# A change to a kernel

A Trainium2 kernel in Tile for eight cores. Each change is traced through the code before it is run; then its result is given, and at the end why.

## The inputs

From the reference program:

~~~python
kernel_name = 'mk_adj_resnorm_d4_adj_r2_5aefa1'
~~~

The reference program's inputs, by name, type and shape, before any split over the cores:

~~~text
x: bfloat16 [64, 128, 256]
adj: bfloat16 [64, 128, 128]
L0_gnn_W1: bfloat16 [512, 256]
L0_gnn_b1: bfloat16 [512]
L0_gnn_gamma: bfloat16 [512]
L0_gnn_beta: bfloat16 [512]
L0_gnn_W2: bfloat16 [256, 512]
L0_gnn_b2: bfloat16 [256]
L1_gnn_W_qk: bfloat16 [128, 256]
L1_gnn_W_v: bfloat16 [256, 256]
L2_gnn_Wv: bfloat16 [256, 256]
L2_gnn_bv: bfloat16 [256]
L2_gnn_aw: bfloat16 [512, 1]
L2_gnn_ab: bfloat16 [1]
L2_gnn_Wk: bfloat16 [3, 256, 256]
L2_gnn_bk: bfloat16 [3, 256]
L3_gnn_w: bfloat16 [256, 256]
L3_gnn_a: bfloat16 [256]
~~~

## The kernel

This version passes the check below. Lines that stand in the diff are not repeated here, as marked.

~~~python
import concourse.bass as bass
import concourse.tile as tile
from concourse import mybir
from concourse.libnrt import (
    PhysicalAddress,
    get_dma_mask_from_physical,
    logical_to_physical_core_id,
)
from concourse.masks import make_identity
from concourse.replica_groups import CoreAddress
BF = mybir.dt.bfloat16
F16 = mybir.dt.float16
F32 = mybir.dt.float32
ALU = mybir.AluOpType
ACT = mybir.ActivationFunctionType
AX = mybir.AxisListType
EIGHT = ("core_a", "core_b", "hbm")
NG = 8
PAIRS = 4
D = 256
EPS = 1e-5
def input_shard_spec():
    return {"x": (EIGHT, None, None), "adj": (EIGHT, None, None)}
def _route_to_rank0(arm):
    node = arm.pa.node_id
    base = arm.logical - arm.logical % 8
    me = arm.pa.phys
    peer = logical_to_physical_core_id(base, node)
    addr = CoreAddress.from_physical(peer)
    return addr.pnc, addr.rid, get_dma_mask_from_physical(me, peer)
def kernel(tc, ins, outs):
    nc = tc.nc
    out = outs[0]
    V, S, G, T = nc.vector, nc.scalar, nc.gpsimd, nc.tensor
    import contextlib
    with contextlib.ExitStack() as st:
        cpool = st.enter_context(tc.sbuf_pool(name="const", bufs=1))
        gpool = st.enter_context(tc.sbuf_pool(name="graphs", bufs=1))
        wk = st.enter_context(tc.sbuf_pool(name="work", bufs=4))
        sm = st.enter_context(tc.sbuf_pool(name="small", bufs=8))
        ps = st.enter_context(tc.psum_pool(name="ps", bufs=8))
        def bank(shape, dt=F32):
            return ps.tile(shape, dt, tag="ps", name="ps")
        adj = gpool.tile([128, NG, 128], BF, name="adj")
        x = gpool.tile([128, NG, D], BF, name="x")
        adj_d = ins["adj"][:, :, :].rearrange("g c e -> c g e")
        x_d = ins["x"][:, :, :].rearrange("g c d -> c g d")
        w1 = cpool.tile([128, 4, 256], BF, name="w1")
# ... lines 49 to 164 stand in the diff
            for i, b in enumerate(blocks):
# ... lines 166 to 210 stand in the diff
            for j, m in enumerate((wv2, w3)):
                transpose_into(vT[:, j, :, :].rearrange("p a b -> p (a b)"),
                               [m[:, k, o * 128:(o + 1) * 128] for o in range(2) for k in range(2)], idb, BF, scopy)
            yield
            for j in range(3):
                pu = bank([128, 2, 128])
                for k in range(2):
# ... lines 218 to 260 stand in the diff
                for i in range(2):
                    T.transpose(p[:, k, i, :], src[:, i, k * 128:(k + 1) * 128], idh[:])
            t = wk.tile([128, 2, 2, 128], F16, name=name)
            scopy(t[:].rearrange("p a b c -> p (a b c)"), p[:].rearrange("p a b c -> p (a b c)"))
            return t
        def layers(pr_):
# ... lines 267 to 319 stand in the diff
            qk = wk.tile([128, 2, 128], F16, name="qk")
            b = bank([128, 512])
            for i in range(2):
                for k in range(2):
                    T.matmul(b[:, i * 128:(i + 1) * 128], lhsT=xT[:, k, i, :], rhs=wqkv[:, k, 0:128],
                             start=k == 0, stop=k == 1)
            scopy(flat(qk[:]), b[:, 0:256])
            yield
# ... lines 328 to 376 stand in the diff
            S.activation(flat(e2[:]), b[:, 0:256], ACT.Exp, bias=cb[:, 1:2], scale=0.2)
            y2 = wk.tile([128, 2, 256], F16, name="y2")
            yp = bank([128, 2, 256])
            for i in range(2):
                for k in range(2):
                    T.matmul(yp[:, i, :], lhsT=xT[:, k, i, :], rhs=wkk[:, 2, k, :], start=k == 0, stop=k == 1)
            yield
            V.tensor_tensor(e1[:], e1[:], e2[:], op=ALU.max)
            al = wk.tile([128, 2, 128], BF, name="al")
            V.tensor_tensor(al[:], e1[:], adjT[:, gs, :], op=ALU.mult)
            scopy(y2[:], yp[:])
            yield
# ... lines 389 to 401 stand in the diff
            y1 = wk.tile([128, 2, 256], F16, name="y1")
            yp = bank([128, 2, 256])
            for i in range(2):
                for k in range(2):
                    T.matmul(yp[:, i, :], lhsT=xT[:, k, i, :], rhs=wkk[:, 1, k, :], start=k == 0, stop=False)
                T.matmul(yp[:, i, :], lhsT=tr[:, i, :], rhs=y2[:, i, :], start=False, stop=True)
            scopy(y1[:], yp[:])
# ... lines 409 to 433 stand in the diff
            e2 = wk.tile([128, 2, 128], BF, name="e2")
            S.activation(e1[:], th[:], ACT.Exp, scale=8.0)
            S.activation(e2[:], th[:], ACT.Exp, scale=0.8)
            xw = wk.tile([128, 2, 256], F16, name="xw")
# ... lines 438 to 444 stand in the diff
            V.tensor_tensor(al[:], e1[:], adjT[:, gs, :], op=ALU.mult)
            scopy(xw[:], yp[:])
            yield
            z = wk.tile([128, 2, 256], F16, name="z")
# ... lines 449 to 468 stand in the diff
            try:
                next(gen)
# ... lines 471 to 498 stand in the diff
~~~

## The check

Each version is built for the chip and then run in the instruction-level simulator with its race detector on. The run must end, and the outputs must be finite and agree with the reference within bounds. A version can fail by a data race, a semaphore race, a deadlock, NaN or inf, wrong values, a read of memory that it has not written, or a refusal by the build. The simulator fills memory that was never written with NaN and refuses most reads of bytes that still belong to an earlier tile. Tile gives a tile its slot at its first write; tiles of one tag take their slots in the order in which the code first writes them, while other ready work may be reordered; a deadlock over slots is found when the kernel is built.

## Change 1, to the kernel above

~~~diff
--- before.py
+++ after.py
@@ -49,116 +49,109 @@
         w2 = cpool.tile([128, 2, 512], BF, name="w2")
         gcol = cpool.tile([128, 4], BF, name="gcol")
         bcol = cpool.tile([128, 4], BF, name="bcol")
+        b1c = cpool.tile([128, 4], BF, name="b1c")
+        b2bc = cpool.tile([128, 256], BF, name="b2bc")
         wqk = cpool.tile([128, 256], BF, name="wqk")
         wv1 = cpool.tile([128, 2, 256], BF, name="wv1")
         wv2 = cpool.tile([128, 2, 256], BF, name="wv2")
         bvc = cpool.tile([128, 2], BF, name="bvc")
         awc = cpool.tile([128, 4], BF, name="awc")
-        ab = cpool.tile([1, 1], BF, name="ab")
+        ab = cpool.tile([128, 1], BF, name="ab")
         wkk = cpool.tile([128, 3, 2, 256], BF, name="wkk")
-        bk = cpool.tile([3, 256], BF, name="bk")
+        bk = cpool.tile([128, 256], BF, name="bk")
         w3 = cpool.tile([128, 2, 256], BF, name="w3")
         a3c = cpool.tile([128, 2], BF, name="a3c")
-        b1 = cpool.tile([1, 512], BF, name="b1")
-        bias2 = cpool.tile([2, 256], F16, name="bias2")
-        b2s = cpool.tile([2, 256], BF, name="b2s")
         def col(name, n):
             ap = ins[name][:] if len(ins[name].shape) == 1 else ins[name][:, :].rearrange("a b -> (a b)")
             return ap.rearrange("(k p) -> p k", p=128)
-        nc.sync.dma_start(out=adj[:, 0:4, :], in_=adj_d[:, 0:4, :])
-        nc.scalar.dma_start(out=adj[:, 4:8, :], in_=adj_d[:, 4:8, :])
-        nc.sync.dma_start(out=x[:, 0:4, :], in_=x_d[:, 0:4, :])
-        nc.scalar.dma_start(out=w1[:], in_=ins["L0_gnn_W1"][:, :].rearrange("(k p) d -> p k d", p=128))
-        nc.sync.dma_start(out=b1[:], in_=ins["L0_gnn_b1"][:].rearrange("(o n) -> o n", o=1))
+        def row(name, n):
+            return ins[name][:].rearrange("(o n) -> o n", o=1).broadcast_to((128, n))
+        for q in range(PAIRS):
+            (nc.sync, nc.scalar)[q % 2].dma_start(out=adj[:, 2 * q:2 * q + 2, :], in_=adj_d[:, 2 * q:2 * q + 2, :])
+            if q == 1:
+                nc.sync.dma_start(out=x[:, 0:2, :], in_=x_d[:, 0:2, :])
+                nc.scalar.dma_start(out=w1[:], in_=ins["L0_gnn_W1"][:, :].rearrange("(k p) d -> p k d", p=128))
         nc.sync.dma_start(out=w2[:], in_=ins["L0_gnn_W2"][:, :].rearrange("(k p) h -> p k h", p=128))
-        nc.sync.dma_start(out=x[:, 4:8, :], in_=x_d[:, 4:8, :])
+        nc.sync.dma_start(out=b1c[:], in_=col("L0_gnn_b1", 512))
         nc.sync.dma_start(out=gcol[:], in_=col("L0_gnn_gamma", 512))
         nc.sync.dma_start(out=bcol[:], in_=col("L0_gnn_beta", 512))
-        nc.sync.dma_start(out=b2s[:], in_=ins["L0_gnn_b2"][:].rearrange("(o n) -> o n", o=1).broadcast_to((2, 256)))
+        nc.sync.dma_start(out=b2bc[:], in_=row("L0_gnn_b2", 256))
+        nc.sync.dma_start(out=x[:, 2:4, :], in_=x_d[:, 2:4, :])
         nc.sync.dma_start(out=wqk[:], in_=ins["L1_gnn_W_qk"][:, :])
         nc.sync.dma_start(out=wv1[:], in_=ins["L1_gnn_W_v"][:, :].rearrange("(k p) d -> p k d", p=128))
+        nc.sync.dma_start(out=x[:, 4:8, :], in_=x_d[:, 4:8, :])
         nc.sync.dma_start(out=wv2[:], in_=ins["L2_gnn_Wv"][:, :].rearrange("(k p) d -> p k d", p=128))
         nc.sync.dma_start(out=awc[:], in_=col("L2_gnn_aw", 512))
         nc.sync.dma_start(out=bvc[:], in_=col("L2_gnn_bv", 256))
-        nc.sync.dma_start(out=ab[:], in_=ins["L2_gnn_ab"][:].rearrange("(o n) -> o n", o=1))
-        nc.sync.dma_start(out=wkk[:], in_=ins["L2_gnn_Wk"][:, :, :].rearrange("l (k p) o -> p l k o", p=128))
-        nc.sync.dma_start(out=bk[:], in_=ins["L2_gnn_bk"][:, :])
+        nc.sync.dma_start(out=ab[:], in_=row("L2_gnn_ab", 1))
         nc.sync.dma_start(out=w3[:], in_=ins["L3_gnn_w"][:, :].rearrange("(k p) o -> p k o", p=128))
         nc.sync.dma_start(out=a3c[:], in_=col("L3_gnn_a", 256))
+        nc.sync.dma_start(out=wkk[:], in_=ins["L2_gnn_Wk"][:, :, :].rearrange("l (k p) o -> p l k o", p=128))
+        V.memset(bk[:], 0.0)
+        nc.sync.dma_start(out=bk[0:3, :], in_=ins["L2_gnn_bk"][:, :])
+        psp = nc.sync.partition_id()
         idb = cpool.tile([128, 128], BF, name="idb")
         idh = cpool.tile([128, 128], F16, name="idh")
         idf = cpool.tile([128, 128], F32, name="idf")
-        id2 = cpool.tile([128, 128], BF, name="id2")
+        id2 = cpool.tile([128, 128], F16, name="id2")
         ones = cpool.tile([128, 128], BF, name="ones")
         onesf = cpool.tile([128, 128], F32, name="onesf")
         mhalf = cpool.tile([128, 8], F32, name="mhalf")
-        rowl = gpool.tile([2, NG * 128], F16, name="rowl")
         make_identity(nc, idf[:])
         V.tensor_copy(idb[:], idf[:])
         V.tensor_copy(idh[:], idf[:])
         V.tensor_scalar(id2[:], idf[:], 2.0, None, op0=ALU.mult)
-        G.memset(ones[:], 1.0)
-        G.memset(onesf[:], 1.0)
-        G.memset(mhalf[:], -0.5)
-        G.memset(rowl[:], 1.0)
+        V.memset(ones[:], 1.0)
+        V.memset(onesf[:], 1.0)
+        V.memset(mhalf[:], -0.5)
         def flat(t):
             return t.rearrange("p a b -> p (a b)")
         def scopy(o, i):
             S.copy(o, i)
+        def spread(c):
+            return c.broadcast_to((128, 128))
         vcopy = V.tensor_copy
         adjT = gpool.tile([128, NG, 128], BF, name="adjT")
         hT = gpool.tile([128, NG, 128], BF, name="hT")
         hN = gpool.tile([128, NG, 128], BF, name="hN")
         pT = gpool.tile([128, NG, 128], BF, name="pT")
-        bd = gpool.tile([128, 2, NG], F32, name="bd")
         ra = gpool.tile([128, NG], F32, name="ra")
         def adjacency(q):
-            gs = slice(4 * q, 4 * q + 4)
-            pa = bank([128, 4, 128], BF)
-            for i in range(4):
-                T.transpose(pa[:, i, :], adj[:, 4 * q + i, :], idb[:])
+            gs = slice(2 * q, 2 * q + 2)
+            pa = bank([128, 2, 128], BF)
+            for i in range(2):
+                T.transpose(pa[:, i, :], adj[:, 2 * q + i, :], idb[:])
             V.tensor_scalar(hN[:, gs, :], adj[:, gs, :], 0.0, None, op0=ALU.not_equal)
             V.tensor_scalar(hT[:, gs, :], pa[:], 0.0, None, op0=ALU.not_equal)
             scopy(adjT[:, gs, :], pa[:])
             yield
-            pd = bank([128, 3, 4])
-            for i in range(4):
-                g = 4 * q + i
-                T.matmul(pd[:, 0, i:i + 1], lhsT=hN[:, g, :], rhs=ones[:, 0:1], start=True, stop=True)
-                T.matmul(pd[:, 1, i:i + 1], lhsT=hT[:, g, :], rhs=adjT[:, g, 0:1], start=True, stop=True)
-                T.matmul(pd[:, 2, i:i + 1], lhsT=adjT[:, g, :], rhs=ones[:, 0:1], start=True, stop=True)
-            gt = sm.tile([128, 2, 4], F32, name="gt")
-            sf = sm.tile([128, 2, 4], F32, name="sf")
-            V.tensor_scalar(sf[:], pd[:, 0:2, :], 1e-37, None, op0=ALU.max)
-            V.tensor_scalar(gt[:], pd[:, 0:2, :], 0.0, None, op0=ALU.is_gt)
+            pd = bank([128, 512])
+            pdv = pd[:, 256:262].rearrange("p (a b) -> p a b", a=3)
+            for i in range(2):
+                g = 2 * q + i
+                T.matmul(pd[:, 256 + i:257 + i], lhsT=hN[:, g, :], rhs=ones[:, 0:1], start=True, stop=True)
+                T.matmul(pd[:, 258 + i:259 + i], lhsT=hT[:, g, :], rhs=adjT[:, g, 0:1], start=True, stop=True)
+                T.matmul(pd[:, 260 + i:261 + i], lhsT=adjT[:, g, :], rhs=ones[:, 0:1], start=True, stop=True)
+            yield
+            gt = sm.tile([128, 2, 2], F32, name="gt")
+            sf = sm.tile([128, 2, 2], F32, name="sf")
+            bd = sm.tile([128, 2, 2], F32, name="bd")
+            V.tensor_scalar(sf[:], pdv[:, 0:2, :], 1e-37, None, op0=ALU.max)
+            V.tensor_scalar(gt[:], pdv[:, 0:2, :], 0.0, None, op0=ALU.is_gt)
             V.reciprocal(sf[:], sf[:])
-            V.tensor_tensor(bd[:, :, gs], sf[:], gt[:], op=ALU.mult)
-            scopy(ra[:, gs], pd[:, 2, :])
-            yield
-            hd = wk.tile([128, 4, 128], BF, name="hd", bufs=2)
-            for i in range(4):
-                g = 4 * q + i
-                V.tensor_scalar(hd[:, i, :], hN[:, g, :], bd[:, 1, g:g + 1], None, op0=ALU.mult)
-            ph = bank([128, 4, 128], BF)
-            for i in range(4):
-                T.transpose(ph[:, i, :], hd[:, i, :], idb[:])
-            yield
-            hb = wk.tile([128, 4, 128], BF, name="hb", bufs=2)
-            for i in range(4):
-                g = 4 * q + i
-                if i % 2:
-                    S.activation(hb[:, i, :], ph[:, i, :], ACT.Copy, scale=bd[:, 0, g:g + 1])
-                else:
-                    V.tensor_scalar(hb[:, i, :], ph[:, i, :], bd[:, 0, g:g + 1], None, op0=ALU.mult)
-            pp = bank([128, 4, 128])
-            for i in range(4):
-                T.matmul(pp[:, i, :], lhsT=hT[:, 4 * q + i, :], rhs=hb[:, i, :], start=True, stop=True)
-            yield
-            scopy(pT[:, gs, :], pp[:])
-            yield
-            pr = bank([1, 512])
-            T.matmul(pr[:], lhsT=ones[:, 0:1], rhs=flat(pT[:, gs, :]), start=True, stop=True)
-            scopy(rowl[0:1, 512 * q:512 * q + 512], pr[:])
+            V.tensor_tensor(bd[:], sf[:], gt[:], op=ALU.mult)
+            scopy(ra[:, gs], pdv[:, 2, :])
+            yield
+            for i in range(2):
+                T.matmul(pd[:, 128 * i:128 * i + 128], lhsT=spread(bd[:, 1, i:i + 1]), rhs=idf[:], start=True, stop=True)
+            hb = wk.tile([128, 2, 128], BF, name="hb", bufs=2)
+            for i in range(2):
+                V.scalar_tensor_tensor(hb[:, i, :], hT[:, 2 * q + i, :], bd[:, 0, i:i + 1], pd[:, 128 * i:128 * i + 128],
+                                       op0=ALU.mult, op1=ALU.mult)
+            yield
+            for i in range(2):
+                T.matmul(pd[:, 256 + 128 * i:384 + 128 * i], lhsT=hT[:, 2 * q + i, :], rhs=hb[:, i, :], start=True, stop=True)
+            scopy(flat(pT[:, gs, :]), pd[:, 256:512])
             yield
         def transpose_into(dst, blocks, ident, dt, copy):
             p = bank([128, len(blocks), 128], dt)
@@ -166,45 +159,61 @@
                 T.transpose(p[:, i, :], b, ident[:])
             copy(dst, flat(p[:]))
         w1T = cpool.tile([128, 2, 512], BF, name="w1T")
-        w2T = cpool.tile([128, 4, 256], F16, name="w2T")
+        w2T = cpool.tile([128, 4, 257], F16, name="w2T")
         w2r = cpool.tile([128, 4, 256], BF, name="w2r")
         w2g = cpool.tile([128, 4, 256], F16, name="w2g")
+        wb = cpool.tile([128, 256], F16, name="wb")
+        b1f = cpool.tile([128, 4], F32, name="b1f")
         wqkv = cpool.tile([128, 2, 384], BF, name="wqkv")
         ub = cpool.tile([128, 3, 2, 128], F16, name="ub")
         cb = cpool.tile([128, 2], F32, name="cb")
+        w3c = cpool.tile([128, 2, 256], F16, name="w3c")
+        xb = gpool.tile([128, NG, D], F16, name="xb")
         def weights1():
+            vcopy(b1f[:], b1c[:])
             for k in range(2):
                 transpose_into(w1T[:, k, :], [w1[:, h, k * 128:(k + 1) * 128] for h in range(4)], idb, BF,
                                (scopy, vcopy)[k])
             yield
         def weights2():
+            G.tensor_scalar(b2h[:], b2bc[:], 0.5, 0.0, op0=ALU.mult, op1=ALU.add)
+            G.tensor_copy(bvb[:], bcol[:].unsqueeze(2).to_broadcast((128, 4, 128)))
             for j in range(2):
                 transpose_into(flat(w2r[:, 2 * j:2 * j + 2, :]),
                                [w2[:, k, h * 128:(h + 1) * 128] for h in (2 * j, 2 * j + 1) for k in range(2)],
-                               idb, BF, vcopy)
+                               idb, BF, scopy)
             gf = cpool.tile([128, 4], F32, name="gf")
             vcopy(gf[:], gcol[:])
             yield
-            pb = bank([1, 256])
-            for h in range(4):
-                T.matmul(pb[:], lhsT=bcol[:, h:h + 1], rhs=w2r[:, h, :], start=h == 0, stop=h == 3)
-            vcopy(bias2[:], b2s[:])
-            vcopy(bias2[0:1, :], pb[:])
-            onh = cpool.tile([128, 128], F16, name="onh")
-            G.memset(onh[:], 1.0 / 512)
-            pm = bank([128, 256])
+            pm = bank([128, 2, 256])
             for h in range(4):
                 V.tensor_scalar(w2g[:, h, :], w2r[:, h, :], gf[:, h:h + 1], None, op0=ALU.mult)
-                T.matmul(pm[:], lhsT=onh[:], rhs=w2g[:, h, :], start=h == 0, stop=h == 3)
-            yield
+                T.matmul(pm[:, 0, :], lhsT=onh[:], rhs=w2g[:, h, :], start=h == 0, stop=h == 3)
             for h in range(4):
-                V.tensor_tensor(w2T[:, h, :], pm[:], w2g[:, h, :], op=ALU.subtract)
-            yield
+                T.matmul(pm[:, 1, :], lhsT=bvb[:, h, :], rhs=w2r[:, h, :], start=h == 0, stop=h == 3)
+            yield
+            for h in range(4):
+                V.tensor_tensor(w2T[:, h, 0:256], w2g[:, h, :], pm[:, 0, :], op=ALU.subtract)
+            scopy(wb[:], pm[:, 1, :])
+            yield
+        onh = cpool.tile([128, 128], F16, name="onh")
+        V.memset(onh[:], 1.0 / 512)
+        V.memset(w2T[:, :, 256:257], 1.0)
+        b2h = cpool.tile([128, 256], BF, name="b2h")
+        bvb = cpool.tile([128, 4, 128], BF, name="bvb")
         def weights3():
-            for k in range(2):
-                transpose_into(wqkv[:, k, :],
-                               [wqk[:, k * 128:(k + 1) * 128]] + [wv1[:, o, k * 128:(k + 1) * 128] for o in range(2)],
-                               idb, BF, scopy)
+            sv = sm.tile([128, 2], F32, name="sv")
+            wvr = cpool.tile([128, 2, 256], F32, name="wvr")
+            for k in range(2):
+                p = bank([128, 3, 128], BF)
+                for j, b in enumerate([wqk[:, k * 128:(k + 1) * 128]] + [wv1[:, o, k * 128:(k + 1) * 128] for o in range(2)]):
+                    T.transpose(p[:, j, :], b, idb[:])
+                scopy(wqkv[:, k, 0:128], p[:, 0, :])
+                S.activation(wvr[:, k, :], flat(p[:, 1:3, :]), ACT.Copy, accum_out=sv[:, k:k + 1])
+            yield
+            V.tensor_scalar(sv[:], sv[:], 1.0 / 256, None, op0=ALU.mult)
+            for k in range(2):
+                V.tensor_scalar(wqkv[:, k, 128:384], wvr[:, k, :], sv[:, k:k + 1], None, op0=ALU.subtract)
             yield
         def weights4():
             vT = cpool.tile([128, 2, 2, 256], BF, name="vT")
@@ -218,43 +227,35 @@
                     for o in range(2):
                         v = (awc[:, o:o + 1], awc[:, 2 + o:3 + o], a3c[:, o:o + 1])[j]
                         T.matmul(pu[:, k, :], lhsT=vT[:, j // 2, o, k * 128:(k + 1) * 128],
-                                 rhs=v.broadcast_to((128, 128)) if False else vbc[j][:, o, :], start=o == 0, stop=o == 1)
+                                 rhs=spread(v), start=o == 0, stop=o == 1)
                 scopy(ub[:, j, :, :], pu[:])
             pc = bank([128, 1])
             n = 0
             for o in range(2):
                 for j in range(2):
-                    T.matmul(pc[:], lhsT=vbc[3][:, o, :], rhs=awc[:, 2 * j + o:2 * j + o + 1], start=n == 0, stop=False)
+                    T.matmul(pc[:], lhsT=spread(bvc[:, o:o + 1]), rhs=awc[:, 2 * j + o:2 * j + o + 1],
+                             start=n == 0, stop=n == 3)
                     n += 1
-            T.matmul(pc[:], lhsT=ones[0:1, :], rhs=ab[:], start=False, stop=True)
-            vcopy(cb[:, 0:1], pc[:])
-            V.tensor_scalar(cb[:, 1:2], pc[:], 0.2, None, op0=ALU.mult)
-            yield
-        vbc = [cpool.tile([128, 2, 128], BF, name="vbc%d" % j) for j in range(4)]
-        def weights4a():
-            for j, (t, o0) in enumerate(((awc, 0), (awc, 2), (a3c, 0), (bvc, 0))):
-                for o in range(2):
-                    G.tensor_copy(vbc[j][:, o, :], t[:, o0 + o:o0 + o + 1].to_broadcast((128, 128)))
+            V.tensor_tensor(cb[:, 0:1], pc[:], ab[:], op=ALU.add)
+            V.tensor_scalar(cb[:, 1:2], cb[:, 0:1], 0.2, None, op0=ALU.mult)
+            yield
+            s3 = sm.tile([128, 2], F32, name="s3")
+            V.reduce_sum(s3[:], w3[:], axis=AX.X)
+            V.tensor_scalar(s3[:], s3[:], 1.0 / 256, None, op0=ALU.mult)
+            for k in range(2):
+                V.tensor_scalar(w3c[:, k, :], w3[:, k, :], s3[:, k:k + 1], None, op0=ALU.subtract)
             yield
         fin = gpool.tile([128, NG, D], BF, name="fin")
-        def pow_rstd(var, name="rstd"):
-            t = sm.tile([128, 2], F32, name="ve")
-            r = sm.tile([128, 2], F32, name=name)
-            G.tensor_scalar(t[:], var, EPS, None, op0=ALU.add)
-            G.tensor_tensor(r[:], t[:], mhalf[:, 0:2], op=ALU.pow)
+        def power(v):
+            r = sm.tile([128, 2], F32, name="rstd")
+            G.tensor_tensor(r[:], v, mhalf[:, 0:2], op=ALU.pow)
             return r
-        def layer_norm(dst, z):
-            bs = sm.tile([128, 2, 6], F32, name="bs")
-            mv = sm.tile([128, 2, 2], F32, name="mv")
-            for i in range(2):
-                V.bn_stats(bs[:, i, :], z[:, i, :])
-            for i in range(2):
-                V.bn_aggr(mv[:, i, :], bs[:, i, :])
-            r = pow_rstd(mv[:, :, 1])
-            yield
-            for i in range(2):
-                V.tensor_scalar(dst[:, i, :], z[:, i, :], mv[:, i, 0:1], r[:, i:i + 1],
-                                op0=ALU.subtract, op1=ALU.mult)
+        def mean_square(z):
+            sq = wk.tile([128, 2, 256], BF, name="sq", bufs=2)
+            ss = sm.tile([128, 2], F32, name="ss")
+            for i in range(2):
+                S.activation(sq[:, i, :], z[:, i, :], ACT.Square, scale=0.0625, accum_out=ss[:, i:i + 1])
+            return ss
         def transposed(src, name):
             p = bank([128, 2, 2, 128], F16)
             for k in range(2):
@@ -267,53 +268,66 @@
             g0 = 2 * pr_
             gs = slice(g0, g0 + 2)
             p = bank([128, 2, 2, 128])
-            for i in range(2):
-                for k in range(2):
-                    T.matmul(p[:, i, k, :], lhsT=x[:, g0 + i, k * 128:(k + 1) * 128], rhs=pT[:, g0 + i, :],
+            for k in range(2):
+                for i in range(2):
+                    T.matmul(p[:, k, i, :], lhsT=x[:, g0 + i, k * 128:(k + 1) * 128], rhs=pT[:, g0 + i, :],
                              start=True, stop=True)
-            pxT = wk.tile([128, 2, 2, 128], BF, name="pxT")
-            scopy(pxT[:], p[:])
-            yield
-            r = wk.tile([128, 2, 512], F16, name="r")
-            s1 = sm.tile([128, 2], F32, name="s1")
-            s2 = sm.tile([128, 2], F32, name="s2")
-            rsq = wk.tile([128, 512], BF, name="rsq", bufs=2)
-            for i in range(2):
-                p = bank([128, 512])
-                T.matmul(p[:], lhsT=ones[0:1, :], rhs=b1[:], start=True, stop=False)
-                for k in range(2):
-                    T.matmul(p[:], lhsT=pxT[:, i, k, :], rhs=w1T[:, k, :], start=False, stop=k == 1)
-                S.activation(r[:, i, :], p[:], ACT.Relu, accum_out=s1[:, i:i + 1])
-                S.activation(rsq[:], r[:, i, :], ACT.Square, accum_out=s2[:, i:i + 1])
+            pxT = wk.tile([128, 2, 256], BF, name="pxT")
+            scopy(flat(pxT[:]), p[:].rearrange("p a b c -> p (a b c)"))
+            for i in range(2):
+                G.tensor_tensor(xb[:, g0 + i, :], x[:, g0 + i, :], b2h[:], op=ALU.add)
+            yield
+            rT = wk.tile([128, 4, 256], F16, name="rT", bufs=2)
+            rq = wk.tile([128, 4, 256], BF, name="rq", bufs=2)
+            for hh in range(2):
+                p = bank([128, 2, 256])
+                for j in range(2):
+                    h = 2 * hh + j
+                    for k in range(2):
+                        T.matmul(p[:, j, :], lhsT=w1T[:, k, h * 128:(h + 1) * 128], rhs=pxT[:, k, :],
+                                 start=k == 0, stop=k == 1)
+                S.activation(rT[:, 2 * hh, :], p[:, 0, :], ACT.Relu, bias=b1f[:, 2 * hh:2 * hh + 1])
+                V.tensor_scalar(rT[:, 2 * hh + 1, :], p[:, 1, :], b1f[:, 2 * hh + 1:2 * hh + 2], 0.0, op0=ALU.add, op1=ALU.max)
+                V.tensor_tensor(rq[:, 2 * hh:2 * hh + 2, :], rT[:, 2 * hh:2 * hh + 2, :], rT[:, 2 * hh:2 * hh + 2, :], op=ALU.mult)
+                yield
+            rw = [bank([128, 512]) for i in range(2)]
+            st_ = sm.tile([128, 2, 2], F32, name="st")
+            for i in range(2):
+                for h in range(4):
+                    T.matmul(rw[i][:, 0:257], lhsT=rT[:, h, i * 128:(i + 1) * 128], rhs=w2T[:, h, :], start=h == 0, stop=h == 3)
+                for h in range(4):
+                    T.matmul(rw[i][:, 257:258], lhsT=rq[:, h, i * 128:(i + 1) * 128], rhs=ones[:, 0:1], start=h == 0, stop=h == 3)
+                V.tensor_scalar(st_[:, :, i], rw[i][:, 256:258], 1.0 / 512, None, op0=ALU.mult)
             yield
             vr = sm.tile([128, 2], F32, name="vr")
-            V.scalar_tensor_tensor(vr[:], s1[:], -1.0 / (512 * 512), s1[:], op0=ALU.mult, op1=ALU.mult)
-            V.scalar_tensor_tensor(vr[:], s2[:], 1.0 / 512, vr[:], op0=ALU.mult, op1=ALU.add)
-            rs = pow_rstd(vr[:])
-            yield
-            p2 = wk.tile([128, 2, 128], BF, name="p2")
-            for i in range(2):
-                V.tensor_scalar(p2[:, i, :], pT[:, g0 + i, :], rs[:, i:i + 1], None, op0=ALU.mult)
-            phTs = []
-            for i in range(2):
-                p = bank([128, 4, 128])
-                for h in range(4):
-                    T.matmul(p[:, h, :], lhsT=r[:, i, h * 128:(h + 1) * 128], rhs=p2[:, i, :], start=True, stop=True)
-                phT = wk.tile([128, 4, 128], F16, name="phT", bufs=8)
-                S.mul(phT[:], p[:], -1.0)
-                phTs.append(phT)
-            yield
+            V.scalar_tensor_tensor(vr[:], st_[:, 0, :], -1.0, st_[:, 0, :], op0=ALU.mult, op1=ALU.mult)
+            V.scalar_tensor_tensor(vr[:], st_[:, 1, :], EPS, vr[:], op0=ALU.add, op1=ALU.add)
+            rs = power(vr[:])
+            yield
+            t = wk.tile([128, 2, 256], F16, name="t")
+            for i in range(2):
+                V.scalar_tensor_tensor(t[:, i, :], rw[i][:, 0:256], rs[:, i:i + 1], wb[:], op0=ALU.mult, op1=ALU.add)
+            yield
+            zp = bank([128, 2, 256])
+            for i in range(2):
+                T.matmul(zp[:, i, :], lhsT=id2[:], rhs=xb[:, g0 + i, :], start=True, stop=False)
+                T.matmul(zp[:, i, :], lhsT=pT[:, g0 + i, :], rhs=t[:, i, :], start=False, stop=True)
             z = wk.tile([128, 2, 256], F16, name="z")
-            zp = bank([128, 2, 256])
-            for i in range(2):
-                T.matmul(zp[:, i, :], lhsT=id2[:], rhs=x[:, g0 + i, :], start=True, stop=False)
-                T.matmul(zp[:, i, :], lhsT=rowl[:, (g0 + i) * 128:(g0 + i + 1) * 128], rhs=bias2[:], start=False, stop=False)
-                for h in range(4):
-                    T.matmul(zp[:, i, :], lhsT=phTs[i][:, h, :], rhs=w2T[:, h, :], start=False, stop=h == 3)
             scopy(z[:], zp[:])
             yield
+            bs = sm.tile([128, 2, 6], F32, name="bs")
+            mv = sm.tile([128, 2, 2], F32, name="mv")
+            for i in range(2):
+                V.bn_stats(bs[:, i, :], z[:, i, :])
+            for i in range(2):
+                V.bn_aggr(mv[:, i, :], bs[:, i, :])
+            vr = sm.tile([128, 2], F32, name="vr")
+            V.tensor_scalar(vr[:], mv[:, :, 1], EPS, None, op0=ALU.add)
+            r = power(vr[:])
+            yield
             x1 = wk.tile([128, 2, 256], F16, name="x1")
-            yield from layer_norm(x1, z)
+            for i in range(2):
+                V.tensor_scalar(x1[:, i, :], z[:, i, :], mv[:, i, 0:1], r[:, i:i + 1], op0=ALU.subtract, op1=ALU.mult)
             yield
             xT = transposed(x1, "x1T")
             yield
@@ -328,49 +342,52 @@
             for i in range(2):
                 T.matmul(b[:, 256 + 64 * i:320 + 64 * i], lhsT=adjT[:, g0 + i, :], rhs=qk[:, i, 64:128],
                          start=True, stop=True)
-            qa = wk.tile([128, 2, 64], F32, name="qa")
+            qa = wk.tile([128, 2, 64], F32, name="qa", bufs=2)
             ww = sm.tile([128, 2], F32, name="ww")
-            V.tensor_tensor(qa[:], b[:, 256:384].rearrange("p (a b) -> p a b", a=2), qk[:, :, 0:64], op=ALU.mult)
-            V.reduce_sum(ww[:], qa[:], axis=AX.X)
-            yield
-            T.transpose(b[0:2, 384:512], ww[:], idf[:])
-            mx = sm.tile([2, 1], F32, name="mx")
-            V.reduce_max(mx[:], b[0:2, 384:512], axis=AX.X)
-            dg = sm.tile([2, 2], F32, name="dg")
-            V.tensor_scalar(dg[:], idf[0:2, 0:2], mx[:], None, op0=ALU.mult)
-            yield
-            T.matmul(b[:, 0:2], lhsT=onesf[0:2, :], rhs=dg[:], start=True, stop=True)
+            for i in range(2):
+                V.scalar_tensor_tensor(qa[:, i, :], b[:, 256 + 64 * i:320 + 64 * i], 1.0, qk[:, i, 0:64],
+                                       op0=ALU.mult, op1=ALU.mult, accum_out=ww[:, i:i + 1])
+            yield
+            for i in range(2):
+                T.matmul(b[:, 128 * i:128 * i + 128], lhsT=spread(ww[:, i:i + 1]), rhs=idf[:], start=True, stop=True)
+            vp = bank([128, 2, 256])
+            for i in range(2):
+                for k in range(2):
+                    T.matmul(vp[:, i, :], lhsT=xT[:, k, i, :], rhs=wqkv[:, k, 128:384], start=k == 0, stop=k == 1)
+            mx = sm.tile([128, 2], F32, name="mx")
+            V.reduce_max(mx[:], b[:, 0:256].rearrange("p (a b) -> p a b", a=2), axis=AX.X)
             wm = sm.tile([128, 2], F32, name="wm")
-            V.tensor_tensor(wm[:], ww[:], b[:, 0:2], op=ALU.subtract)
+            V.tensor_tensor(wm[:], ww[:], mx[:], op=ALU.subtract)
             ee = sm.tile([128, 2], F32, name="ee")
             S.activation(ee[:], wm[:], ACT.Exp, scale=0.125)
             yield
-            T.matmul(b[:, 4:6], lhsT=onesf[:], rhs=ee[:], start=True, stop=True)
+            T.matmul(b[:, 384:386], lhsT=onesf[:], rhs=ee[:], start=True, stop=True)
             rr = sm.tile([128, 2], F32, name="rr")
-            V.reciprocal(rr[:], b[:, 4:6])
+            V.reciprocal(rr[:], b[:, 384:386])
             V.tensor_tensor(rr[:], ee[:], rr[:], op=ALU.mult)
-            vp = bank([128, 2, 256])
-            for i in range(2):
-                for k in range(2):
-                    T.matmul(vp[:, i, :], lhsT=xT[:, k, i, :], rhs=wqkv[:, k, 128:384], start=k == 0, stop=k == 1)
             yield
             z = wk.tile([128, 2, 256], F16, name="z")
             for i in range(2):
                 V.scalar_tensor_tensor(z[:, i, :], vp[:, i, :], rr[:, i:i + 1], x1[:, i, :],
                                        op0=ALU.mult, op1=ALU.add)
+            ss = mean_square(z)
+            yield
+            vr = sm.tile([128, 2], F32, name="vr")
+            V.tensor_scalar(vr[:], ss[:], EPS, None, op0=ALU.add)
+            r = power(vr[:])
             yield
             x2 = wk.tile([128, 2, 256], F16, name="x2")
-            yield from layer_norm(x2, z)
+            for i in range(2):
+                V.tensor_scalar(x2[:, i, :], z[:, i, :], r[:, i:i + 1], None, op0=ALU.mult)
             yield
             xT = transposed(x2, "x2T")
             yield
             b = bank([128, 512])
-            for i in range(2):
-                o = slice(128 * i, 128 * i + 128)
-                for k in range(2):
-                    T.matmul(b[:, o], lhsT=xT[:, k, i, :], rhs=ub[:, 0, k, :], start=k == 0, stop=False)
-                for k in range(2):
-                    T.matmul(b[:, o], lhsT=ub[:, 1, k, :], rhs=xT[:, k, i, :], start=False, stop=k == 1)
+            for k in range(2):
+                T.matmul(b[:, 0:256], lhsT=ub[:, 1, k, :], rhs=flat(xT[:, k, :, :]), start=k == 0, stop=False)
+            for i in range(2):
+                for k in range(2):
+                    T.matmul(b[:, 128 * i:128 * i + 128], lhsT=xT[:, k, i, :], rhs=ub[:, 0, k, :], start=False, stop=k == 1)
             e1 = wk.tile([128, 2, 128], BF, name="e1")
             e2 = wk.tile([128, 2, 128], BF, name="e2")
             S.activation(flat(e1[:]), b[:, 0:256], ACT.Exp, bias=cb[:, 0:1])
@@ -389,13 +406,13 @@
             for i in range(2):
                 T.matmul(b[:, i:1 + i], lhsT=al[:, i, :], rhs=ones[:, 0:1], start=True, stop=True)
             ri = sm.tile([128, 2], F32, name="ri")
+            rib = sm.tile([128, 2], BF, name="rib")
             V.tensor_scalar(ri[:], b[:, 0:2], 1e-12, None, op0=ALU.add)
-            V.reciprocal(ri[:], ri[:])
-            dr = wk.tile([128, 2, 128], BF, name="dr")
-            for i in range(2):
-                V.tensor_scalar(dr[:, i, :], idb[:], ri[:, i:i + 1], None, op0=ALU.mult)
-            yield
-            T.matmul(b[:, 256:512], lhsT=ones[:], rhs=flat(dr[:]), start=True, stop=True)
+            with nc.allow_low_precision(reason="row scale of a bf16 matrix"):
+                V.reciprocal(rib[:], ri[:])
+            yield
+            for i in range(2):
+                T.matmul(b[:, 256 + 128 * i:384 + 128 * i], lhsT=spread(rib[:, i:i + 1]), rhs=idb[:], start=True, stop=True)
             tr = wk.tile([128, 2, 128], BF, name="tr")
             V.tensor_tensor(tr[:], b[:, 256:512].rearrange("p (a b) -> p a b", a=2), al[:], op=ALU.mult)
             yield
@@ -409,25 +426,36 @@
             yield
             yp = bank([128, 2, 256])
             for i in range(2):
-                T.matmul(yp[:, i, :], lhsT=ones[0:3, :], rhs=bk[:], start=True, stop=False)
+                T.matmul(yp[:, i, :], lhsT=ones[:], rhs=bk[:], start=True, stop=False)
                 for k in range(2):
                     T.matmul(yp[:, i, :], lhsT=xT[:, k, i, :], rhs=wkk[:, 0, k, :], start=False, stop=False)
                 T.matmul(yp[:, i, :], lhsT=tr[:, i, :], rhs=y1[:, i, :], start=False, stop=True)
             z = wk.tile([128, 2, 256], F16, name="z")
-            V.scalar_tensor_tensor(z[:], yp[:], 0.0, x2[:], op0=ALU.max, op1=ALU.add)
+            zs = sm.tile([128, 2], F32, name="zs")
+            for i in range(2):
+                V.scalar_tensor_tensor(z[:, i, :], yp[:, i, :], 0.0, x2[:, i, :], op0=ALU.max, op1=ALU.add,
+                                       accum_out=zs[:, i:i + 1])
+            ss = mean_square(z)
+            yield
+            vr = sm.tile([128, 2], F32, name="vr")
+            zm = sm.tile([128, 2], F32, name="zm")
+            V.tensor_scalar(zm[:], zs[:], 1.0 / 256, None, op0=ALU.mult)
+            V.scalar_tensor_tensor(vr[:], zm[:], -1.0, zm[:], op0=ALU.mult, op1=ALU.mult)
+            V.scalar_tensor_tensor(vr[:], vr[:], EPS, ss[:], op0=ALU.add, op1=ALU.add)
+            r = power(vr[:])
             yield
             x3 = wk.tile([128, 2, 256], F16, name="x3")
-            yield from layer_norm(x3, z)
+            for i in range(2):
+                V.tensor_scalar(x3[:, i, :], z[:, i, :], zm[:, i:i + 1], r[:, i:i + 1], op0=ALU.subtract, op1=ALU.mult)
             yield
             xT = transposed(x3, "x3T")
             yield
             b = bank([128, 512])
-            for i in range(2):
-                o = slice(128 * i, 128 * i + 128)
-                for k in range(2):
-                    T.matmul(b[:, o], lhsT=xT[:, k, i, :], rhs=ub[:, 2, k, :], start=k == 0, stop=False)
-                for k in range(2):
-                    T.matmul(b[:, o], lhsT=ub[:, 2, k, :], rhs=xT[:, k, i, :], start=False, stop=k == 1)
+            for k in range(2):
+                T.matmul(b[:, 0:256], lhsT=ub[:, 2, k, :], rhs=flat(xT[:, k, :, :]), start=k == 0, stop=False)
+            for i in range(2):
+                for k in range(2):
+                    T.matmul(b[:, 128 * i:128 * i + 128], lhsT=xT[:, k, i, :], rhs=ub[:, 2, k, :], start=False, stop=k == 1)
             th = wk.tile([128, 2, 128], F32, name="th")
             S.activation(flat(th[:]), b[:, 0:256], ACT.Tanh, scale=0.125)
             e1 = wk.tile([128, 2, 128], BF, name="e1")
@@ -438,7 +466,7 @@
             yp = bank([128, 2, 256])
             for i in range(2):
                 for k in range(2):
-                    T.matmul(yp[:, i, :], lhsT=xT[:, k, i, :], rhs=w3[:, k, :], start=k == 0, stop=k == 1)
+                    T.matmul(yp[:, i, :], lhsT=xT[:, k, i, :], rhs=w3c[:, k, :], start=k == 0, stop=k == 1)
             yield
             V.tensor_tensor(e1[:], e1[:], e2[:], op=ALU.max)
             al = wk.tile([128, 2, 128], BF, name="al")
@@ -449,20 +477,59 @@
             up = bank([128, 2, 256])
             for i in range(2):
                 T.matmul(b[:, i:i + 1], lhsT=al[:, i, :], rhs=ones[:, 0:1], start=True, stop=True)
+            for i in range(2):
                 T.matmul(up[:, i, :], lhsT=al[:, i, :], rhs=xw[:, i, :], start=True, stop=True)
             rt = sm.tile([128, 2], F32, name="rt")
             V.reciprocal(rt[:], b[:, 0:2])
             V.tensor_tensor(rt[:], rt[:], ra[:, gs], op=ALU.mult)
+            yield
             for i in range(2):
                 V.scalar_tensor_tensor(z[:, i, :], up[:, i, :], rt[:, i:i + 1], x3[:, i, :], op0=ALU.mult, op1=ALU.add)
-            yield
-            yield from layer_norm(fin[:, gs, :], z)
-            yield
-        SKEW = 5
-        plan = [(0.0, 0, adjacency(0)), (2.5, 1, weights1()), (4.5, 2, adjacency(1)), (5.5, 3, weights2()),
-                (9.0, 4, weights3()), (8.5, 5, weights4a()), (14.0, 6, weights4())]
+            ss = mean_square(z)
+            yield
+            vr = sm.tile([128, 2], F32, name="vr")
+            V.tensor_scalar(vr[:], ss[:], EPS, None, op0=ALU.add)
+            r = power(vr[:])
+            yield
+            for i in range(2):
+                V.tensor_scalar(fin[:, g0 + i, :], z[:, i, :], r[:, i:i + 1], None, op0=ALU.mult)
+            yield
+            send(pr_)
+            yield
+            yield
+            yield
+            store(pr_)
+        gat = gpool.tile([128, 8, NG, D], BF, name="gat")
+        out_v = out[:, :, :].rearrange("(r g) c d -> c r g d", r=8)
+        cc = st.enter_context(tc.collective(replica_groups=[list(range(8))], sems=PAIRS, shared_outs=[gat[:]]))
+        started = []
+        def send(p):
+            gs = slice(2 * p, 2 * p + 2)
+            for arm in tc.SwitchCoreId([mybir.EngineType.Pool], n=128):
+                if arm.logical % 8 == 0:
+                    if not started:
+                        cc.wait_entry_barrier(synchronizes=[])
+                    inc = 0
+                    for rk in range(1, 8):
+                        peer = logical_to_physical_core_id(arm.logical + rk, arm.pa.node_id)
+                        inc += bin(get_dma_mask_from_physical(peer, arm.pa.phys)).count("1")
+                    cc.wait_inc(cc.sems[p], inc, acquire=[gat[:, :, gs, :]])
+                else:
+                    pnc, rid, mask = _route_to_rank0(arm)
+                    cc.remote_dma(gat[:, arm.logical % 8, gs, :], fin[:, gs, :], remote_sem=cc.sems[p],
+                                  pid=pnc, routing_id=rid, dma_engine_mask=mask)
+            started.append(p)
+        def store(p):
+            gs = slice(2 * p, 2 * p + 2)
+            with tc.If(psp == 0):
+                nc.sync.dma_start(out=out_v[:, 0, gs, :], in_=fin[:, gs, :])
+                for g in range(2 * p, 2 * p + 2):
+                    nc.sync.dma_start(out=out_v[:, 1:8, g, :], in_=gat[:, 1:8, g, :])
+        SKEW = 6
+        plan = [(0.0, 0, weights1()), (2.5, 1, weights2()), (5.0, 3, weights3()), (9.0, 6, weights4())]
         for pr_ in range(PAIRS):
-            plan.append((6.5 + SKEW * pr_, 10 + pr_, layers(pr_)))
+            plan.append((-5.0 + 2.0 * pr_, 10 + pr_, adjacency(pr_)))
+            plan.append((1.0 + SKEW * pr_, 20 + pr_, layers(pr_)))
         while plan:
             t, n, gen = min(plan, key=lambda e: e[:2])
             plan.remove((t, n, gen))
@@ -471,28 +538,3 @@
                 plan.append((t + 1, n, gen))
             except StopIteration:
                 pass
-        gat = gpool.tile([128, 8, NG, D], BF, name="gat")
-        out_v = out[:, :, :].rearrange("(r g) c d -> c r g d", r=8)
-        with tc.collective(replica_groups=[list(range(8))], sems=PAIRS, shared_outs=[gat[:]]) as cc:
-            for pr_ in range(PAIRS):
-                gs = slice(2 * pr_, 2 * pr_ + 2)
-                for arm in tc.SwitchCoreId([mybir.EngineType.Pool], n=128):
-                    if arm.logical % 8 == 0:
-                        if pr_ == 0:
-                            cc.wait_entry_barrier(synchronizes=[])
-                        inc = 0
-                        for rk in range(1, 8):
-                            peer = logical_to_physical_core_id(arm.logical + rk, arm.pa.node_id)
-                            inc += bin(get_dma_mask_from_physical(peer, arm.pa.phys)).count("1")
-                        cc.wait_inc(cc.sems[pr_], inc, acquire=[gat[:, :, gs, :]])
-                    else:
-                        pnc, rid, mask = _route_to_rank0(arm)
-                        cc.remote_dma(gat[:, arm.logical % 8, gs, :], fin[:, gs, :], remote_sem=cc.sems[pr_],
-                                      pid=pnc, routing_id=rid, dma_engine_mask=mask)
-        pid = nc.partition_id()
-        with tc.If(pid == 0):
-            for pr_ in range(PAIRS):
-                gs = slice(2 * pr_, 2 * pr_ + 2)
-                nc.sync.dma_start(out=out_v[:, 0, gs, :], in_=fin[:, gs, :])
-                for g in range(2 * pr_, 2 * pr_ + 2):
-                    nc.scalar.dma_start(out=out_v[:, 1:8, g, :], in_=gat[:, 1:8, g, :])
~~~

### Trace

1. Hunks in diff order.
 - Constants and loads: new `b1c`, `b2bc`, `[128,1]` `ab`, `[128,256]` `bk` (memset, then DMA of rows 0:3); `rowl`, `b1`, `bias2`, `b2s` removed; `id2` becomes F16; x and adj loads re-split; `psp = nc.sync.partition_id()`.
 - `adjacency`: now per pair; one 512-column bank `pd`; `bd` moves to the small pool; `hb` work tag with bufs=2.
 - Weights: `w2T` is `[128,4,257]`; new `wb`, `b1f`, `w3c`, `xb`, `b2h`, `bvb`, `wvr`; `weights4a` and `vbc` removed, `spread` used instead.
 - - `layers`: transposed hidden layer `rT`, `rq`; two `rw` banks; `t`; `zp`; statistics after L1, L2 and L3 by `accum_out`.
 - Tail: `send` and `store` called inside the generators, `cc` on the ExitStack, SKEW 6, new plan times.

2. Loads. `bk` is zeroed on all 128 partitions before rows 0:3 arrive, so `lhsT=ones[:], rhs=bk[:]` sums three real rows and 125 zero rows, which equals the old `ones[0:3]` product. `ab` is one element repeated over 128 partitions; `cb[:, 0:1]` becomes `pc + ab`, one PSUM input and one SBUF input. Closed.

3. `adjacency`, q=0. `pd[:, 256:262]` takes six one-column products, `pdv` reads them, then columns 0:256 take `spread(bd[:, 1, i:i+1])` times `idf`, which gives bd1[n] in every row. `hb` = hT·bd0[e]·bd1[c]; the old path gave hN transposed, which is hT, with the same two scales. Does a later `start=True` in this bank damage anything? The Trainium skill's PSUM page states that `first_mm` clears bits and not data, and no group here is still accumulating when another begins. For q=3 the slices are 6:8, inside NG=8. Closed by `scopy(flat(pT[:, gs, :]), pd[:, 256:512])`.

4. PSUM in `layers`. `rw[i][:, 0:257]` runs h=0..3 to the end before column 257 starts its own group, so the second clear finds the first complete. A 258-column span is under 512 fp32. In layers L2 and L3, `b[:, 0:256]` opens with start on k=0 and the later 128-column matmuls have `start=False`.

5. The algebra of the new first layer. `id2` (2·I) times `xb` with `xb = x + 0.5*b2` gives 2x + b2. `wb` sits inside `t`, and `pT` multiplies it, so the column-sum factor of the removed `rowl` row is kept. The two minus signs (`S.mul(..., -1.0)` and `pm - w2g`) leave together. Centred `wqkv[:, k, 128:384]` and `w3c` give zero-mean updates, so the mean square serves as variance there; L2 keeps `zm`. The numbers agree, if the operands hold what they should.

6. Who writes each new operand before its first read? The order of the code is set by the driver: `t, n, gen = min(plan, key=lambda e: e[:2])`, `next(gen)`, `plan.append((t + 1, n, gen))`. The plan reads `(0.0, 0, weights1())`, `(2.5, 1, weights2())`, `(5.0, 3, weights3())`, `(9.0, 6, weights4())`, then `adjacency` at -5, -3, -1, 1 and `layers` at 1, 7, 13, 19.

7. First trips by hand. `adjacency(0)` runs at -5, -4, -3, -2, -1, so `pT[:, 0:2]` is written at -1. `weights1` at 0.0 writes `b1f` and `w1T`. At t=1.0 the entries include (1.0, 1x) for `adjacency` and (1.0, 20) for `layers(0)`; the adjacency steps go first, then `layers(0)` step 0. So `pT`, `w1T` and `b1f` are in order.

8. Step 0 of `layers(0)` contains, before its first `yield`, `G.tensor_tensor(xb[:, g0 + i, :], x[:, g0 + i, :], b2h[:], op=ALU.add)`. Is `b2h` written by then? Its only printed writer is in `weights2`: `G.tensor_scalar(b2h[:], b2bc[:], 0.5, 0.0, ...)`, the first statement of that generator, which first runs at t=2.5. Between its creation `b2h = cpool.tile([128, 256], BF, name="b2h")` and the plan, only `onh` and `w2T[:, :, 256:257]` get memsets. A read at 1.0 therefore precedes the write at 2.5 by program order. The closure does not help: the name exists, the bytes do not.

9. Could reordering save it? Dependencies are recorded in traced order. The read comes first, so the later write is a write after that read and is held behind it. Nothing makes the read wait for the write. The tile also has no slot at the read, because a slot comes with the first write. The access stands as a read of an unwritten tile.

10. Is there a second case? `layers(0)` steps: pxT at 1.0, hh=0 at 2.0, hh=1 at 3.0, `rw` at 4.0. Step `rw` reads `w2T[:, h, :]`, all 257 columns. `weights2` runs at 2.5 (w2r, gf), 3.5 (pm) and 4.5, where `V.tensor_tensor(w2T[:, h, 0:256], ...)` is issued. At 4.0 only column 256 has been written by the memset. Columns 0:256 are read half a tick too early. `wb` is written at 4.5 and read at 6.0, which is in order. Pairs 1 to 3 start at 7, 13 and 19, after both writers; only pair 0 is hit.

11. Remaining weights. `wqkv` is written at 5.0 and 6.0 and read from step 10, t=11. `weights4` writes `ub` and `cb` at t=10; L2 reads them near t=19. In order.

12. Banks. Live across yields: `pd` at most two at a time, `pm` one, per pair at most two (`rw`, or `b` with `vp` or `yp`). With skew 6 the sum of the combinations tried is at most about six of eight. No slot cycle was found over PSUM. `rT`, `rq`, `hb`, `sq` with bufs=2 live only a few ticks, shorter than the skew.

13. Tail. The four sends use `cc.sems[p]` one per pair, `started` puts the entry barrier in the first send only, and each `store` on `nc.sync` follows its own `send` by three steps. Rank 0's Pool wait holds back later Pool work there, but no other rank's send waits for those results in the printed lines. How `cc` behaves while other work is traced inside it is not printed.

14. Weighing. The `b2h` read at t=1.0 is certain on every schedule and is met first; the `w2T` read at 4.0 is a second of the same kind. NaN would follow if such a read were let through, and a slot cycle is conceivable since the slot comes only with the held-back write, but the fault itself is a read of a tile that nothing has written. The forecast is a failure as a read of unwritten memory.

Verdict before the run: it reads memory that it has not written, or goes out of bounds (chance of passing: 4 in 100).

### Result

The version read memory that it had not written, or went out of bounds.

~~~text
concourse.bass_interp.WorkerFailure: Worker process crashed during simulation: 1 (exit code 1), 2 (exit code 1), 3 (exit code 1), 4 (exit code 1), 5 (exit code 1), 6 (exit code 1), 7 (exit code 1), 8 (exit code 1)
Worker 1 raised RuntimeError: Attempt to read data for sbuf tensor b2h_189 (id: 48) accessed memory that's uninitialized
(The other workers' errors are in this exception's `raised`, and on stderr.)
~~~

## Why change 1 failed

Another version passed the same check. Against the failing version:

~~~diff
--- before.py
+++ after.py
@@ -171,12 +171,12 @@
         xb = gpool.tile([128, NG, D], F16, name="xb")
         def weights1():
             vcopy(b1f[:], b1c[:])
+            G.tensor_scalar(b2h[:], b2bc[:], 0.5, 0.0, op0=ALU.mult, op1=ALU.add)
             for k in range(2):
                 transpose_into(w1T[:, k, :], [w1[:, h, k * 128:(k + 1) * 128] for h in range(4)], idb, BF,
                                (scopy, vcopy)[k])
             yield
         def weights2():
-            G.tensor_scalar(b2h[:], b2bc[:], 0.5, 0.0, op0=ALU.mult, op1=ALU.add)
             G.tensor_copy(bvb[:], bcol[:].unsqueeze(2).to_broadcast((128, 4, 128)))
             for j in range(2):
                 transpose_into(flat(w2r[:, 2 * j:2 * j + 2, :]),
@@ -387,7 +387,7 @@
                 T.matmul(b[:, 0:256], lhsT=ub[:, 1, k, :], rhs=flat(xT[:, k, :, :]), start=k == 0, stop=False)
             for i in range(2):
                 for k in range(2):
-                    T.matmul(b[:, 128 * i:128 * i + 128], lhsT=xT[:, k, i, :], rhs=ub[:, 0, k, :], start=False, stop=k == 1)
+                    T.matmul(b[:, 128 * i:128 * i + 128], lhsT=xT[:, k, i, :], rhs=ub[:, 0, k, :], start=False, stop=i + k == 2)
             e1 = wk.tile([128, 2, 128], BF, name="e1")
             e2 = wk.tile([128, 2, 128], BF, name="e2")
             S.activation(flat(e1[:]), b[:, 0:256], ACT.Exp, bias=cb[:, 0:1])
@@ -455,7 +455,7 @@
                 T.matmul(b[:, 0:256], lhsT=ub[:, 2, k, :], rhs=flat(xT[:, k, :, :]), start=k == 0, stop=False)
             for i in range(2):
                 for k in range(2):
-                    T.matmul(b[:, 128 * i:128 * i + 128], lhsT=xT[:, k, i, :], rhs=ub[:, 2, k, :], start=False, stop=k == 1)
+                    T.matmul(b[:, 128 * i:128 * i + 128], lhsT=xT[:, k, i, :], rhs=ub[:, 2, k, :], start=False, stop=i + k == 2)
             th = wk.tile([128, 2, 128], F32, name="th")
             S.activation(flat(th[:]), b[:, 0:256], ACT.Tanh, scale=0.125)
             e1 = wk.tile([128, 2, 128], BF, name="e1")
@@ -526,7 +526,7 @@
                 for g in range(2 * p, 2 * p + 2):
                     nc.sync.dma_start(out=out_v[:, 1:8, g, :], in_=gat[:, 1:8, g, :])
         SKEW = 6
-        plan = [(0.0, 0, weights1()), (2.5, 1, weights2()), (5.0, 3, weights3()), (9.0, 6, weights4())]
+        plan = [(0.0, 0, weights1()), (0.5, 1, weights2()), (5.0, 3, weights3()), (9.0, 6, weights4())]
         for pr_ in range(PAIRS):
             plan.append((-5.0 + 2.0 * pr_, 10 + pr_, adjacency(pr_)))
             plan.append((1.0 + SKEW * pr_, 20 + pr_, layers(pr_)))
~~~

The driver fixes traced order: `min(plan, key=lambda e: e[:2])` and `plan.append((t + 1, n, gen))`. `layers(0)` starts at 1.0, and its first step issues `G.tensor_tensor(xb[:, g0 + i, :], x[:, g0 + i, :], b2h[:], op=ALU.add)`. The only writer of `b2h`, `G.tensor_scalar(b2h[:], b2bc[:], 0.5, 0.0, ...)`, stood first in `weights2`, planned at 2.5. The read is traced first, so nothing orders it after the write, and the write can only follow it. The message names `b2h_189` as uninitialized. The deciding rule is that Tile records dependencies in traced order: a read waits only for a write traced before it.

The repair puts the write into the first step of `weights1`, at 0.0, just after the copy to `b1f`, and starts `weights2` at 0.5. Either move alone orders `b2h`. The second also puts `w2T[:, h, 0:256]` at 2.5, before its read at 4.0; the failing version wrote it at 4.5, a fault the message does not reach. The repair cures both.

A chip would be harmed too: the Pool add would take whatever bytes lay in SBUF, and the later write cannot correct `xb` for pair 0 (not run).

The trace in hindsight. The forecast was right. Steps 7 and 8 decided it: read at 1.0, write at 2.5. Step 10's second fault, `w2T` written at 4.5 and read at 4.0, recounts correctly; the passing version lacks it.

False: step 8, "Between its creation ... only `onh` and `w2T[:, :, 256:257]` get memsets"; both memsets stand above `b2h = cpool.tile(...)`.

False of `cc.wait_inc`: step 13, "Rank 0's Pool wait holds back later Pool work there"; `cc.wait_inc` without `block_collective=True` executes nothing and holds no engine by itself; later accesses to the acquired slice of `gat` wait.

Step 12's "about six of eight" is a guess. The run reached the simulator, which settles step 14's conceivable slot cycle at build; step 13 rested on unprinted `cc` behaviour.

To carry over. When setup work is split into generators scheduled by time keys, list for each slice of a tile the key of its first write and of its first read, for the earliest consumer, and require the write's key to come first.
